# A change to a kernel

A Trainium2 kernel in Tile. Each change is traced through the code before it is run; then its result is given, and at the end why.

## The inputs

From the reference program:

~~~python
kernel_name = 'mk_cond_resid_d4_seqx_r4_20ee24'
~~~

The reference program's inputs, by name, type and shape:

~~~text
x: float32 [4, 512, 512]
cond_2048: float32 [4, 512]
L0_cond_W_emb: float32 [512, 1024]
L0_cond_b_emb: float32 [1024]
L0_cond_g_norm: float32 [512]
L0_cond_W_qkv: float32 [512, 1536]
L0_cond_g_q: float32 [32]
L0_cond_g_k: float32 [32]
L0_cond_W_out: float32 [512, 512]
L1_cond_W_ih: float32 [512, 1536]
L1_cond_W_hh: float32 [512, 1536]
L1_cond_b_ih: float32 [1536]
L1_cond_b_hh: float32 [1536]
L3_cond_b: float32 [512]
~~~

## The kernel

This version passes the check below. Parts that the changes do not touch are left out, as marked.

~~~python
from contextlib import ExitStack
import concourse.bass as bass
import concourse.tile as tile
from concourse import mybir
from concourse.masks import make_identity
F16 = mybir.dt.float16
F32 = mybir.dt.float32
I32 = mybir.dt.int32
AF = mybir.ActivationFunctionType
ALU = mybir.AluOpType
AX = mybir.AxisListType
ENG = mybir.EngineType
B, T, D, H = 4, 512, 512, 16
P = 128
NB = T // 32
EPS = 1e-6
WS = 256.0
IWS = 1.0 / WS
KS_SCALE = 32.0
PE_SLOT = 1550
SC_ = 225
SLOT0, NS0 = 1900, 40
OFF2 = 120
WARM = 384
GI_T = 2
PR0 = {k: (-180, 2) for k in ("LK", "S", "TP", "AV")}
PR0["RL"] = (-140, 0)
PR = dict(LX=(86, 0), XH=(-226, 0), Q=(-27, 0), R=(-389, 0), ON=(-294, 0),
          TO=(-110, 0), WO=(-65, 0), GI=(-82, 0), C1=(130, 0),
          TX=(130, 0), LK=(159, 1.1), S=(4, 4.8), TP=(52, 4.7), AV=(115, 2.6))
PR1 = dict(PR, ON=(305, 0), TO=(-313, 0), WO=(-28, 0), GI=(-131, 0),
           LK=(128, 0.3), S=(67, 5.1), TP=(100, 6.1), AV=(-432, 6.6))
COLS = {SC_: 384, 680: 256, 137: 64, 150: 128, 330: 128, 140: 256, 111: 256, 123: 256}
DVE_B, ACT_B, POOL_B = 1130, 1900, 3300
class Task:
    def __init__(self, name, deps=(), chunks=(), stages=(), acq=(), rel=(), settle=0, stage_lag=None, after=(), prio=0):
        self.name, self.deps, self.chunks, self.stages = name, list(deps), list(chunks), list(stages)
        self.acq, self.rel, self.settle = list(acq), list(rel), settle
        self.after = list(after)
        self.prio = prio
        self.ci = 0
        self.si = 0
        self.started = False
        self.pe_step = None
        self.next_stage = None
        self.done = None
        self.stage_lag = stage_lag or [1] * len(self.stages)
class Queue:
    def __init__(self, caps):
        self.free = dict(caps)
        self.pending = []
        self.step = 0
    def add(self, tasks):
        self.pending = sorted(self.pending + list(tasks), key=lambda t: t.prio)
    def _ready(self, t):
        return (all(d.done is not None and d.done <= self.step for d in t.deps)
                and all(d.started for d in t.after))
    def _start(self, t):
        if t.started:
            return True
        if not self._ready(t):
            return False
        need = {}
        for tag in t.acq:
            need[tag] = need.get(tag, 0) + 1
        if any(self.free[tag] < n for tag, n in need.items()):
            return False
        for tag in t.acq:
            self.free[tag] -= 1
        t.started = True
        return True
    def _finish_chunks(self, t):
        t.pe_step = self.step
        t.next_stage = self.step + (t.stage_lag[0] if t.stages else 0)
        if not t.stages:
            self._complete(t)
    def _complete(self, t):
        t.done = self.step + t.settle
        for tag in t.rel:
            self.free[tag] += 1
    def head(self, budget):
        left = dict(budget)
        for t in self.pending:
            if t.done is not None:
                continue
            if not t.chunks and not t.started and self._start(t):
                t.pe_step = self.step
                t.next_stage = self.step
                if not t.stages:
                    self._complete(t)
                    continue
            if t.started and t.ci >= len(t.chunks) and t.si < len(t.stages) and t.next_stage <= self.step:
                ops = t.stages[t.si]
                cost = {}
                for e, c, _ in ops:
                    cost[e] = cost.get(e, 0) + c
                if all(left.get(e, 1e9) >= c or left.get(e) == budget.get(e) for e, c in cost.items()):
                    for e, c, fn in ops:
                        if e in left:
                            left[e] -= c
                        fn()
                    t.si += 1
                    if t.si == len(t.stages):
                        self._complete(t)
                    else:
                        t.next_stage = self.step + t.stage_lag[t.si]
        self.pending = [t for t in self.pending if t.done is None]
    def pe(self, budget):
        left = budget
        self.cols = 0
        for t in self.pending:
            if t.done is not None or t.ci >= len(t.chunks):
                continue
            if not self._start(t):
                continue
            while t.ci < len(t.chunks) and t.chunks[t.ci][0] <= left:
                c, fn = t.chunks[t.ci]
                fn()
                left -= c
                self.cols += COLS.get(c, 512)
                t.ci += 1
            if t.ci == len(t.chunks):
                self._finish_chunks(t)
        self.pending = [t for t in self.pending if t.done is None]
        return budget - left
    def flush(self, until, budget=1e9, fill=None, hook={}):
        n = 0
        while not all(t.done is not None and t.done <= self.step for t in until):
            self.head({})
            used = self.pe(budget)
            if fill:
                fill(used)
            self.step += 1
            n += 1
            if n in hook:
                hook[n]()
            assert n < 10000, [t.name for t in until if t.done is None]
def body(ctx, tc, x, cond, W_emb, b_emb, g_norm, W_qkv, g_q, g_k, W_out, W_ih, W_hh, b_ih, b_hh, L3_b, out):
    nc = tc.nc
    PS = bass.MemoryType.PSUM
    cst = ctx.enter_context(tc.tile_pool(name="cst", bufs=1))
    drm = ctx.enter_context(tc.tile_pool(name="drm", bufs=1, space=bass.MemoryType.DRAM))
    pg = ctx.enter_context(tc.tile_pool(name="pg", bufs=1, space=PS))
    pb = ctx.enter_context(tc.tile_pool(name="pb", bufs=1, space=PS))
    X = pg.tile([P, 256], F32, name="X")
    NN = cst.tile([P, 16, 4], F32, name="N")
    Yb = pg.tile([P, 512], F32, name="Y")
    Y, idle = Yb[:, 0:128], Yb[:, 128:512]
    def pm(name):
        return pb.tile([P, 512], F32, name=name, tag="m", bufs=2)
    ident = cst.tile([P, P], F32, name="ident")
    make_identity(nc, ident)
    wsI = cst.tile([P, P], F32, name="wsI")
    nc.vector.tensor_scalar(wsI, ident, WS, 1.0, ALU.mult, ALU.mult)
    bones = cst.tile([P, 32], F32, name="bones")
    nc.vector.memset(bones, 0.0)
    nc.vector.tensor_reduce(bones[:, 0:4], ident.rearrange("p (q s) -> p q s", q=4), AX.X, ALU.add)
    def rowmask(n, sel):
        m = cst.tile([P, 1], F32, name=n)
        nc.vector.tensor_reduce(m, sel(ident.rearrange("p (q b s) -> p q b s", q=4, b=8)), AX.XY, ALU.add)
        return m
    mr = mz = rowmask("mr", lambda v: v[:, :, 0, :])
    mh, mn = rowmask("mh", lambda v: v[:, :, 0:4, 1]), rowmask("mn", lambda v: v[:, :, 0:4, 3])
    rows = cst.tile([34, P], F32, name="rows")
    VT = cst.tile([P, 34], F32, name="VT")
    gnT, beT, l3T = VT[:, 0:4], VT[:, 4:12], VT[:, 12:16]
    condT = VT[:, 16:32].rearrange("p (b j) -> p j b", j=4)
    gkk = cst.tile([P, 1], F32, name="gkk")
# ... lines 169 to 181 left out
    AC = cst.tile([P, 4, 4], F32, name="AC")
    SC = cst.tile([P, 4, 4], F32, name="SC")
    RS = cst.tile([P, NB], F32, name="RS")
    Whi = cst.tile([P, 4, 3, D], F16, name="Whi")
    Wlo = cst.tile([P, 4, 3, D], F16, name="Wlo")
    V = cst.tile([P, 16, D], F32, name="V")
    KH = cst.tile([P, 4, B, T], F16, name="KH")
    KL = cst.tile([P, 4, B, T], F16, name="KL")
    CB = cst.tile([P, 3, P], F32, name="CB")
    zz = cst.tile([P, 512], F16, name="zz")
    ZT = [cst.tile([P, 2, 16, 4], F32, name=f"ZT{i}") for i in range(2)]
    D0 = [cst.tile([P, 16, 2], F32, name=f"D0{i}") for i in range(2)]
    BX = [cst.tile([P, 4, 2, 4], F16, name=f"BX{i}") for i in range(2)]
    BY = [cst.tile([P, 4, 4, 4], F16, name=f"BY{i}") for i in range(2)]
# ... lines 196 to 200 left out
    def clear(n=1):
        for _ in range(n):
            nc.tensor.matmul(X, zz[:, 0:128], zz[:, 0:256], start=True, stop=True, skip_group_check=True)
    def keep_warm(n, to=None):
        for _ in range(n):
            nc.tensor.matmul(idle if to is None else to, zz[:, 0:128], zz[:, 0:384], start=to is not None, stop=True, skip_group_check=True)
    nc.tensor.matmul(Yb, zz[:, 0:128], zz, start=True, stop=True, skip_group_check=True)
    clear()
    XD = [drm.tile([P, 2, 4, B, P], F16, name=f"XD{k}") for k in range(4)]
    WD = {n: drm.tile([P, 2, 4, D], F16, name=f"WD{n}") for n in ("o", "q", "r", "z", "n")}
    GD = [drm.tile([4, B, 32, 3, P], F32, name=f"GD{i}") for i in range(NB)]
    def rsqrt_ops(dst, v, n, pool, e):
        y = pool.tile([P, n], F32, name="nw_y", tag=f"nwy{n}", bufs=2)
# ... lines 214 to 216 left out
        vh = pool.tile([P, n], F32, name="nw_v", tag=f"nwv{n}", bufs=2)
        e.tensor_scalar(vh, v, -0.5, 1.0, ALU.mult, ALU.mult)
        yield 1
        for it in range(3):
            t = pool.tile([P, n], F32, name="nw_t", tag=f"nwt{n}", bufs=2)
            e.tensor_tensor(t, y, y, ALU.mult)
            yield 1
            t2 = pool.tile([P, n], F32, name="nw_u", tag=f"nwu{n}", bufs=2)
            e.tensor_tensor(t2, t, vh, ALU.mult)
            yield 1
            o = dst if it == 2 else pool.tile([P, n], F32, name="nw_y", tag=f"nwy{n}", bufs=2)
            if e is nc.vector:
                e.scalar_tensor_tensor(o, t2, 1.5, y, ALU.add, ALU.mult)
            else:
                t3 = pool.tile([P, n], F32, name="nw_w", tag=f"nww{n}", bufs=2)
# ... lines 232 to 235 left out
    def rsqrt(*a):
        for _ in rsqrt_ops(*a):
            pass
    EARLY = ("rt", "qh", "ql", "sq", "rv", "rq", "mx", "nb", "ls", "rqs", "nrq")
    ear = ctx.enter_context(tc.tile_pool(name="ear", bufs=1))
    def at(name, shape, dt=F32, bufs=1, tag=None):
        return (ear if name in EARLY else att).tile(shape, dt, name=name, tag=tag or name, bufs=bufs)
    def x_rows(i):
        return x[:, 32 * i:32 * i + 32, :]
    def load_x(i):
        xb = at("xb", [P, D], bufs=3)
        nc.sync.dma_start(xb, x_rows(i))
        return xb
    def transpose4(dst, src, js=range(4)):
        for j in js:
            nc.tensor.transpose(dst[:, 128 * j:128 * j + 128], src[:, 128 * j:128 * j + 128], ident)
    def ab(t):
        return t.rearrange("p j b -> p (j b)").unsqueeze(2).to_broadcast([P, 16, 32])
    def lt(name, shape, dt=F32, bufs=1, tag=None):
        return lat.tile(shape, dt, name=name, tag=tag or name, bufs=bufs)
    WR = {}
    def load_w(n):
        WR[n] = lt(f"WR{n}", [P, 2, 4, D], F16)
        nc.sync.dma_start(WR[n], WD[n])
    X1, XN_, XT_ = {}, {}, {}
    last = dict(S=[], TP=[], R=[])
    q_ = Queue(dict(m=2, s=3, O=1, P=4, PT=4, xb=3, xhl=1, QS=3, q=1, o=1, gi=1, x1=3, L=3))
    def block_tasks(i):
        first, pre_q = i == 0, i < 2
        tl = []
        s = {}
        def add(name, h=0, **k):
            pr = (PR0, PR1)[i] if i < 2 else PR
            p, dp = pr[name[:2] if name[:2] in pr else name[0]]
            t = Task(name, prio=100 * i + p + dp * h + (OFF2 if i == 2 and p < 0 else 0), **k)
            tl.append(t)
            return t
        def ldx():
            s["xb"] = load_x(i)
        def ldxh(n):
            def f():
                if n == 0:
                    XN_[i // 4] = at("xhl", [P, 2, 4, B, P], F16)
                nc.sync.dma_start(XN_[i // 4][:, n // 4, n % 4], XD[i // 4][:, n // 4, n % 4])
            return f
        if not first:
            LX = add(f"LX{i}", acq=[] if pre_q else ["xb"], stages=[[("DMA", 0, ldx)]], settle=3)
        if i == 2 or (i > 2 and i % 4 == 0):
            XT_[i // 4] = add(f"XH{i}", deps=[XT_[i // 4 - 1]] if i > 2 else [], acq=["xhl"], stages=[[("DMA", 0, ldxh(n))] for n in range(8)], settle=4)
        def turn(dst, src, tag="m"):
            def piece(j):
                def f():
                    if j == 0:
                        s[dst] = pb.tile([P, 512], F32, name="pt_", tag=tag, bufs=2)
                    transpose4(s[dst], s[src], (j,))
                return f
            return [(150, piece(j)) for j in range(4)]
        MMS = [(a, w, k) for a, w in ((0, 0), (1, 0), (0, 1)) for k in range(4)]
        def qch(j, part):
            def f():
                if j == 0 and part == 0:
                    s["pq"] = pm("pq")
                for n in range(2 * part, 2 * part + 2):
                        a, wi, k = MMS[n]
                        xa = s[("xh", "xl")[a]] if pre_q else XN_[i // 4][:, a]
                        xa = xa[:, k, :, 32 * (i % 4):32 * (i % 4) + 32]
                        o = s["pq"][:, 128 * j:128 * j + 128].rearrange("p (b t) -> p b t", b=4)
                        nc.tensor.matmul(o, (s["wq"] if pre_q else WR["q"])[:, wi, k, 128 * j:128 * j + 128], xa, start=(n == 0), stop=(n == 11))
            return f
        def qs0():
            s["qh"] = at("qh", [P, 4, P], F16, bufs=3)
            s["sq"] = at("sq", [P, 4, P])
            f4 = s["pq"].rearrange("p (j t) -> p j t", j=4)
            nc.scalar.activation(s["qh"], f4, AF.Copy, scale=IWS)
            nc.scalar.activation(s["sq"], f4, AF.Square, scale=IWS)
        def qs1():
            s["ql"] = at("ql", [P, 4, P], F16, bufs=3)
            f4 = s["pq"].rearrange("p (j t) -> p j t", j=4)
            nc.vector.scalar_tensor_tensor(s["ql"], f4, IWS, s["qh"], ALU.mult, ALU.subtract)
        if not pre_q:
            Q = add(f"Q{i}", deps=[XT_[i // 4]] + last["R"], acq=["m", "q", "QS"], chunks=[(140, qch(j, u)) for j in range(4) for u in range(6)],
                    stages=[[("ACT", 960, qs0)], [("DVE", 600, qs1)]], rel=["m"] + (["xhl"] if i % 4 == 3 else []))
        def rch():
            s["pr"] = pm("pr")
            for b in range(B):
                nc.tensor.matmul(s["pr"][32 * b:32 * b + 32, 0:128].rearrange("p (j t) -> p j t", j=4), bones,
                                 s["sq"][:, :, 32 * b:32 * b + 32], start=True, stop=True, skip_group_check=True)
        def rs0():
# ... lines 324 to 331 left out
            s["rs"] = rq, v
            if not pre_q:
                s["nw"] = rsqrt_ops(rq, v, 16, ear, nc.gpsimd)
                for _ in range(6):
                    next(s["nw"])
        def rs2():
            for _ in s["nw"]:
                pass
            rs1()
        def rs1():
            rq = s["rs"][0]
            s["rqs"] = at("rqs", [P, 16], bufs=3)
            nc.gpsimd.tensor_scalar(s["rqs"], rq, 1.0 / KS_SCALE, 1.0, ALU.mult, ALU.mult)
            s["nrq"] = at("nrq", [P, 16], bufs=3)
            nc.gpsimd.tensor_scalar(s["nrq"], rq, -1.0 / KS_SCALE, 1.0, ALU.mult, ALU.mult)
        if pre_q:
            R = Task(f"R{i}")
            R.started, R.done = True, 0
            for tag in ("xb", "QS", "L"):
                q_.free[tag] -= 1
        else:
            R = add(f"R{i}", deps=[Q], acq=["m", "L"], chunks=[(330, rch)], stages=[[("DVE", 410, rs0), ("Pool", 1300, lambda: None)], [("Pool", 2000, rs2)]], rel=["m", "q"], settle=1)
        last["R"] = [R]
        s["ks"], s["PX"], s["PT"] = {}, {}, {}
        STask = {}
        TPs = {}
        AVs = {}
        prev_av = None
        def sch(j, q, u):
            def f():
                if u == 0:
                    for r in (q, q + 1):
                        s[("s", j, r)] = pb.tile([P, 512], F32, name="ps", tag="s", bufs=3)
                x_, k_ = (("qh", KH), ("qh", KL), ("ql", KH))[u]
                for b in range(B):
                    for r in (q, q + 1):
                        R_ = slice(32 * r, 32 * r + 32)
                        nc.tensor.matmul(s[("s", j, r)][32 * b:32 * b + 32, :], s[x_][R_, j, 32 * b:32 * b + 32], k_[R_, j, b, :],
                                         start=(u == 0), stop=(u == 2), skip_group_check=True)
            return f
        def smax(j, q):
            def f():
                h = 4 * j + q
                nc.vector.tensor_reduce(s["mx"][:, h:h + 1], s[("s", j, q)], AX.X, ALU.max)
                (nc.vector if first else nc.gpsimd).tensor_tensor(s["nb"][:, h:h + 1], s["mx"][:, h:h + 1], s["nrq"][:, h:h + 1], ALU.mult)
            return f
        def sexp(j, q):
            def f():
                h = 4 * j + q
                pe_ = at("PX", [P, D], bufs=4)
                s["PX"][h] = pe_
                nc.scalar.activation(pe_, s[("s", j, q)], AF.Exp, bias=s["nb"][:, h:h + 1], scale=s["rqs"][:, h:h + 1],
                                     accum_out=s["ls"][:, h:h + 1])
            return f
        def tpch(h, ps=False):
            def piece(j):
                def f():
                    if j == 0:
                        s[("pt", h)] = pb.tile([P, 512], F32, name="ptp", tag="s" if ps else "m", bufs=3 if ps else 2)
                    transpose4(s[("pt", h)], s["PX"][h], (j,))
                return f
            return [(150, piece(j)) for j in range(4)]
        def tps(h):
            def f():
                s["PT"][h] = at("PT", [P, 4, P], bufs=4)
                pt_ = s["PT"][h].rearrange("p k t -> p (k t)")
                if first and h % 2:
                    nc.vector.tensor_copy(pt_, s[("pt", h)])
                else:
                    nc.scalar.activation(pt_, s[("pt", h)], AF.Copy)
            return f
        def avch(h, kt):
            def f():
                if h == 0 and kt == 0:
                    s["po"] = pb.tile([P, 512], F32, name="po", tag="O", bufs=1)
                for b in range(B):
                    nc.tensor.matmul(s["po"][32 * b:32 * b + 32, 32 * h:32 * h + 32],
                                     s["PT"][h][:, kt, 32 * b:32 * b + 32], V[:, 4 * b + kt, 32 * h:32 * h + 32],
                                     start=(kt == 0), stop=(kt == 3), skip_group_check=True)
            return f
        for j in range(4):
            for q in range(4):
                h = 4 * j + q
                if q % 2 == 0:
                    SP = add(f"SP{i}.{h}", h, deps=[R], acq=["s", "s", "P", "P"], after=last["S"], chunks=[(SC_, sch(j, q, u)) for u in range(3)], settle=1)
                    last["S"] = [SP]
                STask[h] = add(f"S{i}.{h}", h, deps=[SP],
                               stages=[[("DVE", 600, smax(j, q)), ("Pool", 150, lambda: None)], [("ACT", 720, sexp(j, q))]],
                               rel=["s"], settle=int(first))
                TPs[h] = add(f"TP{i}.{h}", h, deps=[STask[h]], after=last["TP"], acq=["m", "PT"], chunks=tpch(h),
                             stages=[[("ACT", 490, tps(h))]], rel=["m", "P"], settle=int(first))
                last["TP"] = [TPs[h]]
                dep = [TPs[h]] + ([prev_av] if prev_av else [])
                AVs[h] = add(f"AV{i}.{h}", h, deps=dep, chunks=[(137, avch(h, kt)) for kt in range(4)],
                             acq=["O"] if h == 0 else [], rel=["PT"])
                prev_av = AVs[h]
        def recip():
            s["rl"] = at("rl", [P, 16])
            nc.vector.reciprocal(s["rl"], s["ls"])
        def on():
            recip()
            rl = s["rl"]
            s["o"] = at("o", [P, D])
            nc.vector.tensor_tensor(s["o"].rearrange("p (h d) -> p h d", h=16), s["po"].rearrange("p (h d) -> p h d", h=16),
                                    rl.unsqueeze(2).to_broadcast([P, 16, 32]), ALU.mult)
        def tos():
            s["oh"] = at("oh", [P, 4, P], F16, tag="x1h")
            s["ol"] = at("ol", [P, 4, P], F16, tag="x1l")
            of = s["oh"].rearrange("p j t -> p (j t)")
            nc.scalar.activation(of, s["pto"], AF.Copy)
        def tos1():
            nc.vector.tensor_tensor(s["ol"].rearrange("p j t -> p (j t)"), s["pto"], s["oh"].rearrange("p j t -> p (j t)"), ALU.subtract)
        def resid(dst, j, start):
            J = slice(128 * j, 128 * j + 128)
            nc.tensor.matmul(dst[:, J], s["xb"][:, J], wsI, start=start, stop=False)
            nc.tensor.matmul(dst[:, J], s["o"][:, J], wsI, start=False, stop=False)
        def woch(j, part):
            def f():
                if j == 0 and part < 0:
                    s["pw"] = pm("pw")
                if part < 0:
                    resid(s["pw"], j, True)
                for n in range(max(2 * part, 0), 2 * part + 2):
                        a, wi, k = MMS[n]
                        xa = ("oh", "ol")[a]
                        nc.tensor.matmul(s["pw"][:, 128 * j:128 * j + 128], WR["o"][:, wi, k, 128 * j:128 * j + 128],
                                         s[xa][:, k, :], start=False, stop=(n == 11))
            return f
        def wos():
            X1[i] = lt("x1", [P, D], bufs=3)
            s["x1h"] = at("x1h", [P, 4, P], F16)
            nc.scalar.activation(s["x1h"].rearrange("p j t -> p (j t)"), s["pw"], AF.Copy, scale=IWS)
            nc.scalar.activation(X1[i], s["pw"], AF.Copy, scale=IWS)
        def wos1():
            s["x1l"] = at("x1l", [P, 4, P], F16)
            nc.vector.scalar_tensor_tensor(s["x1l"].rearrange("p j t -> p (j t)"), s["pw"], IWS,
                                           s["x1h"].rearrange("p j t -> p (j t)"), ALU.mult, ALU.subtract)
        def chain():
            ON = add(f"ON{i}", deps=[AVs[15]], acq=["o"], stages=[[("DVE", 800, on)]], stage_lag=[1], rel=["O", "QS", "L"])
            TO = add(f"TO{i}", deps=[ON], acq=["m"], chunks=turn("pto", "o"), stages=[[("ACT", 480, tos)], [("DVE", 600, tos1)]], rel=["m"], settle=1)
            WO = add(f"WO{i}", deps=[TO, LX], acq=["m", "x1"], chunks=[(680 if u < 0 else 111, woch(j, u)) for j in range(4) for u in range(-1, 6)],
                     stages=[[("ACT", 960, wos)], [("DVE", 600, wos1)]], rel=["m", "xb", "o"], settle=1)
            gis = []
            for g, n in enumerate("rzn"):
                def gch(g, n, part):
                    def f():
                        if part == 0:
                            s["pgi" + n] = pm("pgi")
                        c = slice(256 * (part // 12), 256 * (part // 12) + 256)
                        a, wi, k = MMS[part % 12]
                        nc.tensor.matmul(s["pgi" + n][:, c], s[("x1h", "x1l")[a]][:, k, :], WR[n][:, wi, k, c],
                                         start=(part % 12 == 0), stop=(part % 12 == 11))
                    return f
                def gst(g, n):
                    def f():
                        gs = at("gs", [P, 4, P])
                        pj = "p (j q s) -> p q j s"
                        nc.scalar.activation(gs.rearrange("p q (j s) -> p q j s", j=4), s["pgi" + n].rearrange(pj, j=4, q=4), AF.Copy)
                        nc.sync.dma_start(GD[i][:, :, :, g, :].rearrange("q b t c -> (b t) q c"), gs)
                    return f
                gis.append(add(f"GI{i}{n}", deps=[WO], acq=["m", "gi"], chunks=[(123, gch(g, n, p)) for p in range(24)],
                               stages=[[("ACT", 480, gst(g, n))]], rel=["m", "gi"], settle=1))
        if first:
            add("RL0", deps=[STask[15]], stages=[[("DVE", 170, recip)]])
        else:
            chain()
        if not pre_q:
            return tl
        def qall(w, XHL):
            def f():
                s["wq"], (s["xh"], s["xl"]) = w, XHL[0]
                for j in range(4):
                    for u in range(6):
                        qch(j, u)()
            return f
        def qst():
            qs0()
            qs1()
        def tail(nx, ahead):
            J = [slice(128 * j, 128 * j + 128) for j in range(4)]
# ... lines 512 to 529 left out
            for h in range(3):
                for _, fn in nx["tp"](h, True):
                    fn()
                nx["tps"](h)()
            q_.add(ahead)
            q_.flush(ahead)
            X1[i] = lt("x1", [P, D], bufs=3)
            xh, xl = at("x1h", [P, 4, P], F16), at("x1l", [P, 4, P], F16)
            def wo(j):
                resid(pw, j, True)
                for n, (a, wi, k) in enumerate(MMS[:4] + MMS[8:] + MMS[4:8]):
                    nc.tensor.matmul(pw[:, J[j]], WR["o"][:, wi, k, J[j]], (oh, ol)[a][:, k, :], start=False, stop=(n == 11))
            def x1(j):
                nc.scalar.activation(xh[:, j], pw[:, J[j]], AF.Copy, scale=IWS)
                nc.vector.scalar_tensor_tensor(xl[:, j], pw[:, J[j]], IWS, xh[:, j], ALU.mult, ALU.subtract)
                nc.scalar.activation(X1[i][:, J[j]], pw[:, J[j]], AF.Copy, scale=IWS)
            pg = {}
            def gik(k):
                for n in "rzn":
                    if k == 0:
                        pg[n] = pm("pgn") if n == "n" else pb.tile([P, 512], F32, name="pgi" + n, tag="s", bufs=3)
                    for m, (xa, wi) in enumerate(((xh, 0), (xl, 0), (xh, 1))):
                        nc.tensor.matmul(pg[n], xa[:, k, :], WR[n][:, wi, k, :], start=(k == 0 and m == 0), stop=(k == 3 and m == 2))
            def av(h):
                for kt in range(4):
                    nx["av"](h, kt)()
# ... lines 556 to 572 left out
            for g, n in enumerate("rzn"):
# ... lines 574 to 579 left out
                nc.sync.dma_start(GD[i][:, :, :, g, :].rearrange("q b t c -> (b t) q c"), gs[n])
            for tag in ("QS", "L", "xb"):
                q_.free[tag] += 1
            q_.free["x1"] -= 1
            q_.free["P"] += 3
            for n in range(3):
                for t in nx["heads"][n]:
                    t.started, t.done, t.ci = True, q_.step, len(t.chunks)
            return gs
        return dict(tasks=tl, q=qall, qs=qst, r=rch, rs=rs0, rsn=lambda: rsqrt_ops(*s["rs"], 16, ear, nc.vector),
                    rs1=rs1, tail=tail if first else None, tp=tpch, tps=tps, av=avch, heads=[(TPs[h], AVs[h]) for h in range(16)])
    bts = [block_tasks(0), block_tasks(1)]
    need = {i: bts[i]["tasks"] for i in range(2)}
    with ExitStack() as pre_ctx:
        pre = pre_ctx.enter_context(tc.tile_pool(name="pre", bufs=1))
        pre_ctx.enter_context(tc.manual_schedule(engines={ENG.PE, ENG.DVE, ENG.Activation, ENG.Pool, ENG.SP}))
        def pt(name, shape, dt=F32, bufs=1, tag=None):
            return pre.tile(shape, dt, name=name, tag=tag or name, bufs=bufs)
        def stage(src):
            w = pt("wst", [P, 2, D], bufs=5)
            nc.sync.dma_start(w, src)
            return w
        def rows_k(w, c0, k):
            return w[128 * k:128 * k + 128, c0:c0 + 1024].rearrange("p (g c) -> p g c", g=2)
        def rows_2k(w, c0, m):
            return w[256 * m:256 * m + 256, c0:c0 + 512].rearrange("(k p) c -> p k c", p=P)
        XS = {}
        def load_xp(i):
            XS[i] = pt("xp", [P, D], bufs=8)
            nc.sync.dma_start(XS[i], x_rows(i))
        for i in range(4):
            load_xp(i)
        WE = [V[:, 2 * k:2 * k + 2, :] for k in range(4)]
# ... lines 613 to 616 left out
        def scale_shift():
            pss = pb.tile([P, 512], F32, name="pss", tag="O", bufs=1)
# ... lines 619 to 626 left out
            pst = pb.tile([P, 512], F32, name="pst", tag="O", bufs=1)
# ... lines 628 to 637 left out
        def x_sq(kt, c):
            if c == 0:
                sq_[kt] = pt("ssq", [P, 4], bufs=2)
            junk = pt("junk", [P, D])
            nc.scalar.activation(junk, XS[4 * kt + c], AF.Square, accum_out=sq_[kt][:, c:c + 1])
        gens = []
        def run_gens(n=100):
            for _ in range(n):
                for ge in list(gens):
                    if next(ge, 0) == 0:
                        gens.remove(ge)
        def x_newton(kt):
            v = pt("ssv", [P, 4], bufs=2)
            nc.vector.tensor_scalar(v, sq_[kt], 1.0 / D, EPS, ALU.mult, ALU.add)
            gens.append(rsqrt_ops(RS[:, 4 * kt:4 * kt + 4], v, 4, pre, nc.vector))
        YS, PY, XN, XHL = {}, {}, {}, {}
        def x_y(i):
            YS[i] = XS[i]
            nc.scalar.activation(YS[i], XS[i], AF.Copy, scale=RS[:, i:i + 1])
        def x_t(i, tag=None):
            PY[i] = pb.tile([P, 512], F32, name="py", tag=tag, bufs=3 if tag == "s" else 1) if tag else pm("py")
            transpose4(PY[i], YS[i])
        def x_n(i, e):
            kt = i // 4
            if i % 4 == 0:
                XHL[kt] = (pt("XH", [P, 4, B, P], F16, bufs=2), pt("XL", [P, 4, B, P], F16, bufs=2))
            XN[i] = pt("xnp", [P, D], bufs=4)
            xn = XN[i].rearrange("p (a t) -> p a t", t=32)
            nc.vector.tensor_tensor(xn, PY[i].rearrange("p (a t) -> p a t", t=32), ab(AC), ALU.mult)
            if e:
                x_s(i, e)
        def x_s(i, e):
            xn = XN[i].rearrange("p (a t) -> p a t", t=32)
            e.tensor_tensor(xn, xn, ab(SC), ALU.add)
        def x_hl(i, e):
            kt, c = i // 4, i % 4
            xm4 = XN[i].rearrange("p (j b t) -> p j b t", j=4, b=4)
            XH, XL = XHL[kt]
            nc.scalar.activation(XH[:, :, :, 32 * c:32 * c + 32], xm4, AF.Copy)
            e.tensor_tensor(XL[:, :, :, 32 * c:32 * c + 32], xm4, XH[:, :, :, 32 * c:32 * c + 32], ALU.subtract)
        def x_store(kt):
            for a in range(2):
                nc.sync.dma_start(XD[kt][:, a], XHL[kt][a])
# ... lines 681 to 686 left out
        WKV = pt("WKV", [P, 2, 4, 2, D], F16)
        for i in range(4, 8):
            load_xp(i)
        def kv_split(k):
            nc.scalar.activation(WKV[:, 0, k], W4[k], AF.Copy, scale=WS)
            nc.vector.scalar_tensor_tensor(WKV[:, 1, k], W4[k], WS, WKV[:, 0, k], ALU.mult, ALU.subtract)
# ... lines 693 to 709 left out
        def half(n, src, c0, m):
            def f(w):
                if n == "q":
                    o = wq[:, :, 2 * m:2 * m + 2]
                else:
                    o = pt("wsp", [P, 2, 2, D], F16, bufs=2)
                nc.scalar.activation(o[:, 0], w, AF.Copy, scale=WS)
                nc.vector.scalar_tensor_tensor(o[:, 1], w, WS, o[:, 0], ALU.mult, ALU.subtract)
                if n == "q":
                    return [(WD[n][:, :, 2 * m + k, :], o[:, :, k]) for k in range(2)]
                return [(WD[n][:, :, 2 * m:2 * m + 2, :], o)]
            return rows_2k(src, c0, m), f
        def ih(gates, k, scale):
            def f(w):
                o = pt("wsp", [P, 2, 2, D], F16, bufs=2)
                nc.scalar.activation(o[:, 0], w, AF.Copy, scale=scale)
                nc.vector.scalar_tensor_tensor(o[:, 1], w, scale, o[:, 0], ALU.mult, ALU.subtract)
                if len(gates) == 2:
                    return [(WD[g][:, :, k, :], o[:, :, u, :]) for u, g in enumerate(gates)]
                return [(WD[gates][:, :, 2 * k:2 * k + 2, :], o)]
            return (rows_k(W_ih, 0, k) if len(gates) == 2 else rows_2k(W_ih, 1024, k)), f
        def hh(g, k):
            def f(w):
                ks = slice(k, k + 1) if g == 0 else slice(2 * k, 2 * k + 2)
                gs = slice(0, 2) if g == 0 else slice(2, 3)
                hi, lo = (v[:, ks, gs].rearrange("p k g c -> p (k g) c") for v in (Whi, Wlo))
                nc.scalar.activation(hi, w, AF.Copy, scale=WS)
                nc.vector.scalar_tensor_tensor(lo, w, WS, hi, ALU.mult, ALU.subtract)
                return []
            return (rows_k(W_hh, 0, k) if g == 0 else rows_2k(W_hh, 1024, k)), f
        def gate_bias(g):
            def f(w):
                for qq in range(4):
                    r = slice(32 * qq, 32 * qq + 32)
                    c = CB[r, (0, 1, 2)[g], :]
                    v = [w[r, u].rearrange("p (j q s) -> p q j s", j=4, q=4)[:, qq] for u in range(2)]
                    c4, s4 = c.rearrange("p (j s) -> p j s", j=4), pt("cbs", [P, P])[r, :]
                    m = (mr, mz, mn)[g][r]
                    e = nc.gpsimd
                    e.tensor_tensor(s4.rearrange("p (j s) -> p j s", j=4), v[0], v[1], ALU.add)
                    if g == 2:
                        e.tensor_tensor(s4.rearrange("p (j s) -> p j s", j=4), s4.rearrange("p (j s) -> p j s", j=4), v[0], ALU.add)
                    e.tensor_scalar(s4, s4, m, WS, ALU.mult, ALU.mult)
                    if g == 2:
                        h4 = pt("cbh", [P, P])[r, :]
                        e.tensor_scalar(h4.rearrange("p (j s) -> p j s", j=4), v[1], mh[r], WS, ALU.mult, ALU.mult)
                        e.tensor_tensor(s4, s4, h4, ALU.add)
                    if g == 1 and False:
                        e.tensor_tensor(c, c, s4, ALU.add)
                    else:
                        e.tensor_scalar(c, s4, 1.0, 1.0, ALU.mult, ALU.mult)
                return []
# ... lines 762 to 766 left out
        def later_load(n):
            src = later[n][0]
            if not isinstance(src, int):
                return stage(src)
            w = pt("wst", [P, 2, D], bufs=5)
            for u, srcv in enumerate((b_ih, b_hh)):
                nc.sync.dma_start(w[:, u], srcv[512 * src:512 * src + 512].unsqueeze(0).to_broadcast([P, 512]))
            return w
# ... lines 775 to 777 left out
        def proj(v, kt, b):
            p = pb.tile([P, 512], F32, name="pkv", tag="s", bufs=3)
            XH, XL = XHL[kt]
            n = 0
            for k in range(4):
                for (xa, wi) in ((XH, 0), (XL, 0), (XH, 1)):
                    nc.tensor.matmul(p, xa[:, k, b, :], WKV[:, wi, k, v, :], start=(n == 0), stop=(n == 11))
                    n += 1
            return p
        def k_evac(p, kt, b):
            def f():
                if b == 0:
                    KV4[kt] = pt("kv4", [P, 4, 16], bufs=2)
                kr = pt("Kr", [P, D], bufs=7)
                KV4[kt, b] = kr
                nc.scalar.activation(kr, p, AF.Copy, scale=IWS)
                sk = pt("sk", [P, D], bufs=2)
                nc.scalar.activation(sk, p, AF.Square, scale=IWS)
                KV4[kt, b, "s"] = sk
            return f
        def k_red(kt, b):
            def f():
                nc.vector.tensor_reduce(KV4[kt][:, b], KV4[kt, b, "s"].rearrange("p (h d) -> p h d", h=16), AX.X, ALU.add)
            return f
        def k_newton(kt):
            def f():
                kw = pt("kw", [P, 64], bufs=1)
                nc.vector.tensor_scalar(kw, KV4[kt].rearrange("p b h -> p (b h)"), 1.0 / 32, EPS, ALU.mult, ALU.add)
                rk = pt("rk", [P, 64], bufs=2)
                gens.append(rsqrt_ops(rk, kw, 64, pre, nc.vector))
                KV4[kt, "r"] = rk
            return f
        def k_norm(kt, b):
            def f():
                kn = pt("kn", [P, D], bufs=2)
                KV4[kt, b, "n"] = kn
                nc.vector.tensor_tensor(kn.rearrange("p (h d) -> p h d", h=16),
                                        KV4[kt, b].rearrange("p (h d) -> p h d", h=16),
                                        KV4[kt, "r"][:, 16 * b:16 * b + 16].unsqueeze(2).to_broadcast([P, 16, 32]), ALU.mult)
            return f
        def k_t(kt, b):
            def f():
                KV4[kt, b, "t"] = pm("pkt")
                transpose4(KV4[kt, b, "t"], KV4[kt, b, "n"])
            return f
        def k_out(kt, b):
            def f():
                p3 = KV4[kt, b, "t"].rearrange("p (j t) -> p j t", j=4)
                c = slice(128 * kt, 128 * kt + 128)
                nc.scalar.activation(KH[:, :, b, c], p3, AF.Copy, scale=gkk)
                nc.vector.scalar_tensor_tensor(KL[:, :, b, c], p3, gkk, KH[:, :, b, c], ALU.mult, ALU.subtract)
            return f
        def v_evac(p, kt, b):
            def f():
                nc.scalar.activation(V[:, 4 * b + kt, :], p, AF.Copy, scale=IWS)
            return f
        def on(d, g, *fs):
            d[g].extend(fs)
        on(vec, 3, lambda: x_store(0))
        ORDER = [(v, kt, b) for kts in ((0,), (1,), (2, 3)) for v in range(2) for kt in kts for b in range(4)]
        KPOS = (0, 8, 16, 20)
# ... lines 839 to 871 left out
        LW, ST = {}, {}
        slots = [g for g in range(2, 32) if g not in (5, 6, 13, 14, 21, 22, 25, 26)]
        for n in range(len(later)):
            def comp(n=n):
                ST[n] = later[n][1](LW[n])
            def store(n=n):
                for dst, o in ST[n]:
                    nc.sync.dma_start(dst, o)
            def load(n=n):
                LW[n] = later_load(n)
# ... lines 882 to 885 left out
        for g in range(33):
            p = proj(*ORDER[g]) if g < 32 else None
            if ev:
                ev()
            for fn in vec[g]:
                fn()
                run_gens(2)
            run_gens()
            for fn in tr[g]:
                fn()
            if g < 32:
                v, kt, b = ORDER[g]
                ev = (v_evac if v else k_evac)(p, kt, b)
    att = ctx.enter_context(tc.tile_pool(name="att", bufs=1, reuse_waits="tile"))
    lat = ctx.enter_context(tc.tile_pool(name="lat", bufs=1, reuse_waits="tile"))
    def scan_constants():
        for g in G:
            for u in range(4):
                nc.gpsimd.tensor_scalar(g[:, u], CB, 1.0, 1.0, ALU.mult, ALU.mult)
        nc.gpsimd.memset(x2b[0][:, :, 0:6], 0.0)
        for v, c in ((sel, slice(4, 8)), (selY, slice(2, 16, 4))):
            nc.gpsimd.memset(v, 0.0)
            nc.gpsimd.tensor_scalar(v[:, :, c], ident.rearrange("p (b t) -> p t b", b=4)[:, 0:2, :], 1.0, 1.0,
                                    ALU.mult, ALU.mult)
    sel, selY = lt("sel", [P, 2, 8]), lt("selY", [P, 2, 16])
    G = [lt(f"G{i}", [P, 4, 3, P]) for i in range(2)]
    x2b = [lt(f"x2b{i}", [P, 16, 38]) for i in range(2)]
    VC, VU, VM = lt("VC", [P, 4, 7]), lt("VU", [P, 4, 4]), lt("VM", [P, 4, 4])
    with tc.manual_schedule(engines={ENG.PE, ENG.DVE, ENG.Activation, ENG.Pool, ENG.SP}):
        ahead = [t for t in need[1] if t.name in ("SP1.0", "S1.0", "S1.1", "SP1.2", "S1.2")]
        late = [t for t in need[1] if t.name == "S1.3"]
        need[1] = [t for t in need[1] if t not in ahead + late]
        q_.add(need[0] + ahead)
        q_.flush(need[0] + ahead, 1700, lambda used: keep_warm(max(0, int((1050 - used) / 160))), {8: scan_constants})
        gs0 = bts[0]["tail"](bts[1], late)
    for i in range(1, NB):
        if i > 1:
            need[i] = block_tasks(i)
        q_.add(need[i])
    wk = ctx.enter_context(tc.tile_pool(name="wk", bufs=3))
    def load_g(c):
        g, i, t0_ = G[c % 2], c // 8, 4 * (c % 8)
        for qq in range(4):
            nc.sync.dma_start(g[32 * qq + 4:32 * qq + 8, :, 0:2, :], GD[i][qq, :, t0_:t0_ + 4, 0:2, :])
            nc.sync.dma_start(g[32 * qq + 2:32 * qq + 18:4, :, 2, :], GD[i][qq, :, t0_:t0_ + 4, 2, :])
    f = lambda a: a.rearrange("p a k -> p (a k)")
    def seed_first(t, y):
        for qq in range(4 - 4 * y):
            r = 32 * qq
            nc.tensor.matmul(X[r:r + 32, :], ident[:, r:r + 32], CB[:, 0:2].rearrange("p g c -> p (g c)"), start=True, stop=True, skip_group_check=True)
        for qq in range(4 - 4 * y):
            r = 32 * qq
            for g, n in enumerate("rz"):
                nc.tensor.matmul(X[r:r + 8, 128 * g:128 * g + 128], sel[:, t],
                                 gs0[n][:, qq, :], start=False, stop=True, skip_group_check=True)
        for qq in range(4 * y):
            r = 32 * qq
            nc.tensor.matmul(Y[r:r + 32, :], ident[:, r:r + 32], CB[:, 2], start=True, stop=True, skip_group_check=True)
        for qq in range(4 * y):
            r = 32 * qq
            nc.tensor.matmul(Y[r:r + 16, :], selY[:, t], gs0["n"][:, qq, :], start=False, stop=True,
                             skip_group_check=True)
    def seedX(t):
        nc.scalar.activation(X.rearrange("p (g c) -> p g c", g=2), G[(t // 4) % 2][:, t % 4, 0:2, :], AF.Copy)
    def seedY(t):
        nc.scalar.activation(Y, G[(t // 4) % 2][:, t % 4, 2, :], AF.Copy)
    def prep(A, HS, t):
        Bx, By = BX[t % 2], BY[t % 2].rearrange("p k b s -> p (k b) s")
        h4, a4 = (v[:, :, 1].rearrange("p (k b) -> p k b", k=4) for v in (HS, A))
        two = lambda v: v[:, :, 1].unsqueeze(2).to_broadcast([P, 16, 2])
        nc.vector.tensor_tensor(Bx[:, :, 0], h4, a4, ALU.subtract)
        nc.gpsimd.tensor_tensor(By[:, :, 1:3], two(HS), two(A), ALU.subtract)
        nc.scalar.activation(Bx[:, :, 1], a4, AF.Copy)
        nc.scalar.activation(By[:, :, 0:4:3], two(A), AF.Copy)
        HH = wk.tile([P, 16], F32, name="HH", tag="HH")
        nc.gpsimd.tensor_scalar(HH, HS[:, :, 1], 0.5, 1.0, ALU.mult, ALU.mult)
        return Bx, BY[t % 2], HH
    def taps_():
        e = nc.gpsimd
        e.tensor_scalar(VU, condT, 1.0, 1.0, ALU.mult, ALU.mult)
        e.tensor_scalar(VU[:, :, 3], condT[:, :, 3], 1.0, 1.0, ALU.mult, ALU.add)
        e.memset(VC, 0.0)
        for k in range(4):
            e.tensor_tensor(VM, VU, VU[:, :, k:k + 1].to_broadcast([P, 4, 4]), ALU.mult)
            e.tensor_tensor(VC[:, :, k:k + 4], VC[:, :, k:k + 4], VM, ALU.add)
    def conv_tasks(i):
        s = {}
        a = x2b[i % 2]
        def f1(jp):
            if jp == 0:
                s["x4"] = lt("x4", [P, D])
            for j in (2 * jp, 2 * jp + 1):
                nc.scalar.activation(s["x4"][:, 128 * j:128 * j + 128].rearrange("p (b t) -> p b t", b=4), a[:, 4 * j:4 * j + 4, 0:32],
                                     AF.Identity, scale=VC[:, j, 0:1], bias=l3T[:, j:j + 1])
        def tap(k, jp, js=None):
            def g():
                x4 = s["x4"].rearrange("p (a t) -> p a t", t=32)
                for j in js or (2 * jp, 2 * jp + 1):
                    J = slice(4 * j, 4 * j + 4)
                    nc.vector.scalar_tensor_tensor(x4[:, J, :], a[:, J, k:k + 32], VC[:, j, k:k + 1], x4[:, J, :], ALU.mult, ALU.add)
            return g
        def tap_p(k, j):
            def g():
                tm = lt("tm", [P, 4, 32], bufs=2)
                o = s["x4"].rearrange("p (a t) -> p a t", t=32)[:, 4 * j:4 * j + 4, :]
                nc.gpsimd.tensor_scalar(tm, a[:, 4 * j:4 * j + 4, k:k + 32], VC[:, j, k:k + 1], 1.0, ALU.mult, ALU.mult)
                nc.gpsimd.tensor_tensor(o, tm, o, ALU.add)
            return g
        C1 = Task(f"C1{i}", prio=100 * i + PR["C1"][0],
                  stages=[[("ACT", 700, lambda jp=jp: f1(jp))] for jp in range(2)] + ([
                      [("Pool", 900, tap_p(k, j))] + ([("DVE", 526, tap(k, 0))] if j == 2 else []) for k in range(1, 7) for j in (2, 3)] if i < NB - 1 else [
                      [("Pool", 900, tap_p(k, 3)), ("DVE", 526, tap(k, 0)), ("DVE", 300, tap(k, 1, (2,)))] for k in range(1, 7)]),
                  acq=["cv"], rel=["x1"])
        def toc(j):
            def f():
                if j == 0:
                    s["px4"] = pm("px4")
                transpose4(s["px4"], s["x4"], (j,))
            return f
        def tos():
            ob = lt("ob", [P, D], tag="x4")
            nc.scalar.activation(ob, s["px4"], AF.Copy)
            nc.sync.dma_start(out[:, 32 * i:32 * i + 32, :], ob)
        TX = Task(f"TX{i}", prio=100 * i + PR["TX"][0], deps=[C1], acq=["m"], chunks=[(150, toc(j)) for j in range(4)], stages=[[("ACT", 480, tos)]], rel=["m", "cv"])
        return [C1, TX]
    q_.free["cv"] = 1
    CT = {}
    load_g(0)
    HS = wk.tile([P, 16, 2], F32, name="HS", tag="HS")
    nc.vector.memset(HS, 0.0)
    nc.vector.tensor_copy(HS[:, :, 1].rearrange("p (j b) -> p j b", j=4), condT)
    A = wk.tile([P, 16, 2], F16, name="A", tag="A")
    nc.vector.tensor_copy(A, HS)
    with tc.manual_schedule(engines={ENG.PE, ENG.DVE, ENG.Activation, ENG.Pool, ENG.SP}):
# ... lines 1020 to 1022 left out
        for t in range(T):
            i = t // 32
            zt, d0 = ZT[t % 2], D0[t % 2]
            if t % 32 == 0:
                if i == 0:
                    taps_()
                else:
                    q_.flush(CT.get(i - 2, []))
                    CT[i - 1] = conv_tasks(i - 1)
                    q_.add(CT[i - 1])
            if t % 4 == 0 and t + 4 < T:
                due = t // 4 + 1
            if due and due % 8 == 0 and (t % 4 == GI_T or all(u.done is not None and u.done <= q_.step for u in need[due // 8])):
                q_.flush(need[due // 8])
                load_g(due)
                due = None
            elif due and due % 8:
                load_g(due)
                due = None
            q_.head(dict(DVE=DVE_B, ACT=ACT_B, Pool=POOL_B))
            def mm(dst, lhs, M, W, k, cols):
                for qq in range(4):
                    nc.tensor.matmul(dst[32 * qq:32 * qq + M, :], lhs, W[:, k, cols].rearrange("p g (j q s) -> p q g j s", j=4, q=4)[:, qq], start=False, stop=True,
                                     skip_group_check=True)
            for k in range(4):
# ... lines 1048 to 1056 left out
            TX = wk.tile([P, 8, 32], F32, name="TX", tag="TX", bufs=1)
            nc.vector.transpose(TX.rearrange("p a r -> p (a r)"), X)
            S = wk.tile([P, 64], F32, name="S", tag="S", bufs=1)[:, 0:32]
# ... lines 1060 to 1064 left out
            D1 = wk.tile([P, 16, 2], F32, name="D1", tag="D1")
            An = wk.tile([P, 16, 2], F16, name="A", tag="A")
            HSn = wk.tile([P, 16, 2], F32, name="HS", tag="HS")
            TY = wk.tile([P, 2, 4, 4, 4], F32, name="TY", tag="TY", bufs=2)
# ... lines 1069 to 1071 left out
            nc.vector.scalar_tensor_tensor(D1[:, :, 1], zt[:, 1, :, 2], 1.0, HH, ALU.add, ALU.mult)
            if 1 < t + 1 < T:
                seedY(t + 1)
            if t == 0:
                seed_first(1, 0)
                seed_first(1, 1)
            q_.pe(SLOT0 if t < NS0 else PE_SLOT)
            keep_warm(-(-(WARM - q_.cols) // 384), pm("warm")[:, 0:384] if q_.free["m"] else None)
            nc.vector.tensor_tensor_scan(f(An), f(d0), f(D1), 0.0, ALU.mult, ALU.add)
            nc.vector.tensor_tensor_scan(f(HSn), f(d0), f(D1), 0.0, ALU.mult, ALU.add)
            A, HS = An, HSn
            if t + 1 < T:
                Bx, By, HH = prep(A, HS, t + 1)
            nc.gpsimd.tensor_tensor(x2b[i % 2][:, :, 6 + t % 32], X1[i].rearrange("p (a t) -> p a t", t=32)[:, :, t % 32], HS[:, :, 1], ALU.add)
            if t % 32 == 31 and i + 1 < NB:
                nc.gpsimd.tensor_scalar(x2b[(i + 1) % 2][:, :, 0:6], x2b[i % 2][:, :, 32:38], 1.0, 1.0, ALU.mult, ALU.mult)
            q_.step += 1
        ct = conv_tasks(NB - 1)
        q_.add(ct)
        q_.flush(ct)
_INS = ["x", "cond_2048", "L0_cond_W_emb", "L0_cond_b_emb", "L0_cond_g_norm", "L0_cond_W_qkv", "L0_cond_g_q",
        "L0_cond_g_k", "L0_cond_W_out", "L1_cond_W_ih", "L1_cond_W_hh", "L1_cond_b_ih", "L1_cond_b_hh", "L3_cond_b"]
def kernel(**inputs):
# ... lines 1095 to 1099 left out
    args = [nc.dram_tensor(f"in_{n}_dram", a.shape, mybir.dt.from_np(a.dtype), kind="ExternalInput").ap()
            for n, a in arrays.items()]
    args.append(nc.dram_tensor("out_0_dram", (B, T, D), F32, kind="ExternalOutput").ap())
    with tile.TileContext(nc) as tc:
        with ExitStack() as ctx:
            body(ctx, tc, *args)
    if not nc.is_finalized():
        nc.finalize()
    r = run_bass_kernel_spmd(nc, [{f"in_{n}_dram": a for n, a in arrays.items()}], core_ids=[0])
    return r.results[0]["out_0_dram"]
~~~

## The check

Each version is built for the chip and then run in the instruction-level simulator with its race detector on. The run must end, and the outputs must be finite and agree with the reference within bounds. A version can fail by a data race, a semaphore race, a deadlock, NaN or inf, wrong values, a read of memory that it has not written, or a refusal by the build. The simulator fills memory that was never written with NaN and refuses most reads of bytes that still belong to an earlier tile. Tile gives a tile its slot at its first write; tiles of one tag take their slots in the order in which the code first writes them, while other ready work may be reordered; a deadlock over slots is found when the kernel is built. The race detector takes semaphore waits and drains, with what follows from them, as order. Queue order serves between TensorE's matmuls and transposes, except in the row-tile case below; on another engine it does not order a compute instruction's write after an earlier compute instruction's read, whatever the distance. It also counts as data races, when nothing orders them, two engines on one PSUM bank and 32-partition quadrant, reads included; two matmuls from different row tiles of one tiling mode into one bank and quadrant; and two Pool instructions in which different Q7 cores both read or both write the same 16 partitions, the cores being counted from each operand's start partition. A wait on an engine's compute instruction covers its earlier compute instructions. Most reads of SBUF or PSUM bytes last written under another tensor's name are refused, padding included.

## Change 1, to the kernel above

~~~diff
--- before.py
+++ after.py
@@ -31,6 +31,8 @@
 PR1 = dict(PR, ON=(305, 0), TO=(-313, 0), WO=(-28, 0), GI=(-131, 0),
            LK=(128, 0.3), S=(67, 5.1), TP=(100, 6.1), AV=(-432, 6.6))
 COLS = {SC_: 384, 680: 256, 137: 64, 150: 128, 330: 128, 140: 256, 111: 256, 123: 256}
+INS = {SC_: 16, 137: 16, 680: 8, 330: 16, 111: 4}
+PE_INS, PART, INS0, NS1 = 76, 750, 110, 64
 DVE_B, ACT_B, POOL_B = 1130, 1900, 3300
 class Task:
     def __init__(self, name, deps=(), chunks=(), stages=(), acq=(), rel=(), settle=0, stage_lag=None, after=(), prio=0):
@@ -105,22 +107,28 @@
                     else:
                         t.next_stage = self.step + t.stage_lag[t.si]
         self.pending = [t for t in self.pending if t.done is None]
-    def pe(self, budget):
+    def pe(self, budget, ins=1e9, parts=(1e9,)):
         left = budget
         self.cols = 0
-        for t in self.pending:
-            if t.done is not None or t.ci >= len(t.chunks):
-                continue
-            if not self._start(t):
-                continue
-            while t.ci < len(t.chunks) and t.chunks[t.ci][0] <= left:
-                c, fn = t.chunks[t.ci]
-                fn()
-                left -= c
-                self.cols += COLS.get(c, 512)
-                t.ci += 1
-            if t.ci == len(t.chunks):
-                self._finish_chunks(t)
+        for part in parts:
+            for t in self.pending:
+                if t.done is not None or t.ci >= len(t.chunks):
+                    continue
+                if not self._start(t):
+                    continue
+                turn = part if t.name[0] in "GWQ" else 1e9
+                while t.ci < len(t.chunks):
+                    c, fn = t.chunks[t.ci]
+                    if c > min(left, turn) or INS.get(c, 2) > ins:
+                        break
+                    fn()
+                    left -= c
+                    turn -= c
+                    ins -= INS.get(c, 2)
+                    self.cols += COLS.get(c, 512)
+                    t.ci += 1
+                if t.ci == len(t.chunks):
+                    self._finish_chunks(t)
         self.pending = [t for t in self.pending if t.done is None]
         return budget - left
     def flush(self, until, budget=1e9, fill=None, hook={}):
@@ -259,6 +267,7 @@
         nc.sync.dma_start(WR[n], WD[n])
     X1, XN_, XT_ = {}, {}, {}
     last = dict(S=[], TP=[], R=[])
+    mid = {}
     q_ = Queue(dict(m=2, s=3, O=1, P=4, PT=4, xb=3, xhl=1, QS=3, q=1, o=1, gi=1, x1=3, L=3))
     def block_tasks(i):
         first, pre_q = i == 0, i < 2
@@ -313,7 +322,7 @@
             f4 = s["pq"].rearrange("p (j t) -> p j t", j=4)
             nc.vector.scalar_tensor_tensor(s["ql"], f4, IWS, s["qh"], ALU.mult, ALU.subtract)
         if not pre_q:
-            Q = add(f"Q{i}", deps=[XT_[i // 4]] + last["R"], acq=["m", "q", "QS"], chunks=[(140, qch(j, u)) for j in range(4) for u in range(6)],
+            Q = add(f"Q{i}", deps=[XT_[i // 4]] + last["R"], after=mid.get(i - 2, []), acq=["m", "q", "QS"], chunks=[(140, qch(j, u)) for j in range(4) for u in range(6)],
                     stages=[[("ACT", 960, qs0)], [("DVE", 600, qs1)]], rel=["m"] + (["xhl"] if i % 4 == 3 else []))
         def rch():
             s["pr"] = pm("pr")
@@ -421,6 +430,8 @@
                 TPs[h] = add(f"TP{i}.{h}", h, deps=[STask[h]], after=last["TP"], acq=["m", "PT"], chunks=tpch(h),
                              stages=[[("ACT", 490, tps(h))]], rel=["m", "P"], settle=int(first))
                 last["TP"] = [TPs[h]]
+                if i and h == 14:
+                    mid[i] = [TPs[h]]
                 dep = [TPs[h]] + ([prev_av] if prev_av else [])
                 AVs[h] = add(f"AV{i}.{h}", h, deps=dep, chunks=[(137, avch(h, kt)) for kt in range(4)],
                              acq=["O"] if h == 0 else [], rel=["PT"])
@@ -993,7 +1004,7 @@
             return g
         C1 = Task(f"C1{i}", prio=100 * i + PR["C1"][0],
                   stages=[[("ACT", 700, lambda jp=jp: f1(jp))] for jp in range(2)] + ([
-                      [("Pool", 900, tap_p(k, j))] + ([("DVE", 526, tap(k, 0))] if j == 2 else []) for k in range(1, 7) for j in (2, 3)] if i < NB - 1 else [
+                      [("Pool", 900, tap_p(k, j))] for k in range(1, 7) for j in range(4)] if i < NB - 1 else [
                       [("Pool", 900, tap_p(k, 3)), ("DVE", 526, tap(k, 0)), ("DVE", 300, tap(k, 1, (2,)))] for k in range(1, 7)]),
                   acq=["cv"], rel=["x1"])
         def toc(j):
@@ -1075,7 +1086,7 @@
             if t == 0:
                 seed_first(1, 0)
                 seed_first(1, 1)
-            q_.pe(SLOT0 if t < NS0 else PE_SLOT)
+            q_.pe(SLOT0 if t < NS0 else PE_SLOT, INS0 if t < NS1 else PE_INS, (PART, 1e9))
             keep_warm(-(-(WARM - q_.cols) // 384), pm("warm")[:, 0:384] if q_.free["m"] else None)
             nc.vector.tensor_tensor_scan(f(An), f(d0), f(D1), 0.0, ALU.mult, ALU.add)
             nc.vector.tensor_tensor_scan(f(HSn), f(d0), f(D1), 0.0, ALU.mult, ALU.add)
~~~

### Trace

1. Hunks in order.
 - `INS`, `PE_INS, PART, INS0, NS1`: Python constants only.
 - `Queue.pe`: gains an instruction budget `ins` and passes `parts`. Tasks whose name starts with G, W or Q get at most `part` per pass. It alters PE emission order, and so the order in which tags m, s, O are written.
 - `mid = {}`: a dict.
 - `Q{i}`: gains `after=mid.get(i - 2, [])`. It touches tags m, q, QS and xhl in time only.
 - `mid[i] = [TPs[h]]` at h = 14, for i ≥ 1.
 - `C1`: for i < NB-1 all 24 taps go to Pool, one per stage. It touches `x4`, `tm`, `x2b`, `VC`, and the x1 and cv tokens.
 - The call `q_.pe(SLOT0 ..., INS0 if t < NS1 else PE_INS, (PART, 1e9))`.

2. `INS` against the matmul counts.
 - `sch`: 4 b × 2 r × 2 row bands are written as `for b`, `for r in (q, q + 1)`, which is 8 matmuls, counted as 16. `avch` issues 4, counted 16. `rch` issues 4, counted 16. The part<0 `woch` chunk issues `resid` (2) plus two, counted 8. The 111 chunks issue 2, counted 4.
 - The counts look doubled or quadrupled. Perhaps fp32 passes are weighted, but they are only budgets, so the computed values do not rest on them. The largest value, 16, is below 76, so no chunk is barred for ever.

3. Can `pe` run a chunk twice or finish a task twice?
 - Pass 1 finishes a task and calls `_finish_chunks`, leaving `t.ci == len(t.chunks)`. Pass 2 meets `t.ci >= len(t.chunks)` and skips it. A task without chunks is skipped the same way.
 - `self.pending` is rebuilt only after both passes, and `fn()` does not alter it.
 - `flush` calls `self.pe(budget)`, so it gets one pass, `turn` 1e9 and unlimited `ins`, which is the old behaviour. Closed.

4. Can the second pass break PSUM groups or slot order?
 - Chunks of one task still run in index order. The groups of one `pq` or `pw` bank are opened one column range after another: chunk j ends with `stop=(n == 11)` before j+1 starts, so no open group is cleared.
 - Two tasks interleave only in different m tiles, and `m=2` matches `bufs=2`.
 - m is released by `_complete` after stages, which happens in `head`, never between passes. What can be freed between passes is PT, by AV, which has no stages. A TP started in pass 2 takes that token, but its tile is first written in `tps`, a later `head`, after the AV matmuls were emitted. SP has no stages and no rel.
 - `S` keeps `s` until `sexp`. Closed by the token lists.

5. `mid`: can Q wait for ever?
 - i = 2 gives `mid.get(0, [])`, empty because `if i and h == 14` skips block 0. i = 3 waits for TP1.14 to be started. `block_tasks(1)` ran earlier, so the entry exists. The last, i = 15, waits for TP13.14.
 - `_ready` tests `all(d.started for d in t.after)`, and Q takes no token before that.
 - TP(i-2).14 needs SP(i-2), PT, m and R(i-2). R(i-2) needs L, released by ON(i-5), and none of these needs Q(i).
 - XH4 needs xhl from Q3, and Q3 needs TP1.14. No cycle. Closed.

6. Q delayed or stretched: `qh` has bufs 3, with token QS released at ON. `sq` has bufs 1 and is covered by `q`, released by R. `XN_` has token xhl, released by the Q with `i % 4 == 3` at its completion. Slower Q holds tokens longer and never drops one early.

7. C1 on Pool.
 - `tap_p(k, j)` writes `tm` (bufs 2), then `nc.gpsimd.tensor_tensor(o, tm, o, ALU.add)`. All operands are SBUF and span 128 partitions, so each Q7 core stays on its own 16 partitions. The three-dimensional shapes `[P, 4, 32]` agree. `VC[:, j, k:k + 1]` is a [P,1] scalar, used already for j = 2, 3.
 - `x4` is first written by `f1` on ACT for all j in stages 0 and 1, before any tap. Tile orders ACT's write, Pool's update and the PE transposes. Formerly DVE did j = 0, 1; now no DVE access remains there in these blocks.
 - For k = 1 to 6 the new list covers j = 0 to 3: 24 taps, each exactly once. The old list covered j = 2, 3 on Pool and `tap(k, 0)` with its (0, 1) on DVE: the same set. Any difference in rounding is at fp32 level only.

8. C1 lasts longer: 2 + 24 = 26 stages against 14, one per step.
 - It is added at t = 32i and would end near t = 32i + 26 if Pool's 3300 allows: R costs 1300 or 2000, S 150 and a tap 900, so a tap usually fits.
 - If late, `q_.flush(CT.get(i - 2, []))` runs before `x2b[i % 2]` gets its scan writes, except the six carry columns. Those are written at t % 32 == 31 of the previous block, one step before the flush. CT[i-2] was added at the start of block i-1, so 31 steps had passed. A tap with k < 6 emitted after that write would read new columns among 0:6 as old ones.
 - Does it fit? C1 needs about 26 `head` calls, and flushes inside the block also call `head`. Up to about 5 skipped steps fit in 31.
 - Pool skip cases: R stage 1 (1300) leaves 2000 and stage 2 (2000) leaves 1300; with a single S at 150, 900 fits both times. Two S would need DVE 1200 > 1130, so at most one S stage 0 runs per step. R costs at most one stage per step. C1 also needs `cv`, freed by TX of the previous block, which has its own steps before the next add or is flushed. The taps therefore fit, and C1 closes around step 26 to 28 before the carry write.

9. x1 is released later. WO(i) takes x1 after C1(i-3), now near 32(i-2)+26, which is 32i − 38. The deadline is the flush of `need[i]` near 32i − 2. The flush itself must not need an unfinished C1: that flush also runs `head({})`, where `left.get(e, 1e9)` makes every cost fit, so C1 would advance. No token deadlock.

10. Slower GI and the shared tag: `s["oh"]` and `s["x1h"]` share tag x1h with bufs 1.
 - Could `tos` of block i+1 be emitted while GI(i) matmuls still have to read `x1h`? ACT would then wait for a PE instruction behind scan matmuls that need ACT, a cycle. The `o` token is released by WO, so it does not cover GI.
 - Count from AV(i).15 at step τ: ON at τ+1, TO stages at τ+2 and τ+3, WO from τ+4 over about 8 steps at 750, done near τ+14. Then three GIs of 6 chunks a step (4 steps each) have their last chunk near τ+25, sooner with pass 2.
 - Block i+1 before ON(i+1): 16 heads at about 1485 each less a few ahead (PT and P caps 4), plus Q(i+2) and R(i+2) at 3690: near 23,700. Available in those steps: about 800 each beside GI and WO, 1550 otherwise, about 24,000 before fragmentation. ON and TO add two or three steps. TP also has just one m while GI holds the other, and none while Q holds it too, which slows the heads and hands the remainder to GI in pass 2.
 - So GI(i) is emitted before `tos`(i+1) by a small margin in this estimate. It is not proved by a token.

11. `rs0`, parts of `tail` and the start of the loop are left out; the diff does not alter them. Seeds, scan and DMA loads are unchanged, and `load_g` still follows `q_.flush(need[due // 8])`.

12. Weighing: scheduler logic, tokens, taps and operands all close. The riskiest point is the x1h tag with throttled GI, a build deadlock if the margin of step 10 were lost; the closing argument there is the priority of GI in both passes and the m cap. The second is the carry columns of `x2b` with 26 stages in 31 steps. Neither is shown to fail, so the forecast is a pass with deadlock as the chief alternative.

Verdict before the run: it passes the check (chance of passing: 71 in 100).

### Result

The version passed the check. It also gave the right result on a Trainium2 chip.

## Why change 1 passed

A near version deadlocked:

~~~text
DeadlockException: Deadlock detected!
Tile oh_54125 (needed by I-54127, InstActivation from kernel.py::449) is waiting for a slot of tag 'x1h' of pool 'att' (bufs=1); all of that tag's slots are held by x1h_54018.
Tile pgi_54157 (needed by I-54158, InstMatmult from kernel.py::490) is waiting for a slot of tag 'm' of pool 'pb' (bufs=2); all of that tag's slots are held by pgi_54128, pt__54052.
If the tiles on a line above must be live at the same time, raise bufs= for their tag or give some of them another tag.
  line 1111, in kernel: with tile.TileContext(nc) as tc:
~~~

From that version to this one:

~~~diff
--- before.py
+++ after.py
@@ -18,5 +18,5 @@
 IWS = 1.0 / WS
 KS_SCALE = 32.0
-PE_SLOT = 1450
+PE_SLOT = 1550
 SC_ = 225
 SLOT0, NS0 = 1900, 40
@@ -33,5 +33,5 @@
 COLS = {SC_: 384, 680: 256, 137: 64, 150: 128, 330: 128, 140: 256, 111: 256, 123: 256}
 INS = {SC_: 16, 137: 16, 680: 8, 330: 16, 111: 4}
-PE_INS, PART = 84, 500
+PE_INS, PART, INS0, NS1 = 76, 750, 110, 64
 DVE_B, ACT_B, POOL_B = 1130, 1900, 3300
 class Task:
@@ -268,4 +268,5 @@
     X1, XN_, XT_ = {}, {}, {}
     last = dict(S=[], TP=[], R=[])
+    mid = {}
     q_ = Queue(dict(m=2, s=3, O=1, P=4, PT=4, xb=3, xhl=1, QS=3, q=1, o=1, gi=1, x1=3, L=3))
     def block_tasks(i):
@@ -322,5 +323,5 @@
             nc.vector.scalar_tensor_tensor(s["ql"], f4, IWS, s["qh"], ALU.mult, ALU.subtract)
         if not pre_q:
-            Q = add(f"Q{i}", deps=[XT_[i // 4]] + last["R"], acq=["m", "q", "QS"], chunks=[(140, qch(j, u)) for j in range(4) for u in range(6)],
+            Q = add(f"Q{i}", deps=[XT_[i // 4]] + last["R"], after=mid.get(i - 2, []), acq=["m", "q", "QS"], chunks=[(140, qch(j, u)) for j in range(4) for u in range(6)],
                     stages=[[("ACT", 960, qs0)], [("DVE", 600, qs1)]], rel=["m"] + (["xhl"] if i % 4 == 3 else []))
         def rch():
@@ -430,4 +431,6 @@
                              stages=[[("ACT", 490, tps(h))]], rel=["m", "P"], settle=int(first))
                 last["TP"] = [TPs[h]]
+                if i and h == 14:
+                    mid[i] = [TPs[h]]
                 dep = [TPs[h]] + ([prev_av] if prev_av else [])
                 AVs[h] = add(f"AV{i}.{h}", h, deps=dep, chunks=[(137, avch(h, kt)) for kt in range(4)],
@@ -1084,5 +1087,5 @@
                 seed_first(1, 0)
                 seed_first(1, 1)
-            q_.pe(SLOT0 if t < NS0 else PE_SLOT, PE_INS, (PART, 1e9))
+            q_.pe(SLOT0 if t < NS0 else PE_SLOT, INS0 if t < NS1 else PE_INS, (PART, 1e9))
             keep_warm(-(-(WARM - q_.cols) // 384), pm("warm")[:, 0:384] if q_.free["m"] else None)
             nc.vector.tensor_tensor_scan(f(An), f(d0), f(D1), 0.0, ALU.mult, ALU.add)
~~~

The weakest place is tag `x1h` in pool `att`. `s["oh"]` is allocated with `tag="x1h"` and one buffer, and `s["x1h"]` of the previous block uses the same slot until its last `gch` matmul. No token covers this: `o` is returned by WO, before GI. Only emission order does; it is kept safe when every GI of one block is emitted before `tos` of the next.

The near version lost that order. `oh_54125` waits for `x1h_54018`. `pgi_54157` waits for `m`, whose slots are `pgi_54128` and `pt__54052`. Those are likely the previous block's GI tiles and the new block's TO tile. The reads that empty both `m` slots likely stand at or behind the blocked `oh` activation: `tos1` on DVE needs `oh`, and the GI copy comes later on ACT.

There `PART` was 500, which lets a GI run four chunks of 123 in the first pass, so 24 chunks take six steps where the second pass adds none. At 750 it runs six, so four steps. `PE_SLOT` rose from 1450 to 1550, and `after=mid.get(i - 2, [])` keeps Q out until `TP` 14 of block i-2 has started. From step 64 on the instruction budget fell from 84 to 76, which slows the next block's heads; before that it rose to 110 (`INS0`). Which edit sufficed alone is not run.

The deciding rule, slot reuse within a tag, comes from the code and the message; the schedule gives a margin and no guarantee.

The trace in hindsight. Step 10 decided it, naming the near version's tag and the wait of ACT on PE. It closed only by a rough estimate, and left out `PE_INS`: a head costs 24 + 8 + 64 = 96 units against 76 per step. The message routes the cycle through tag `m`, not the scan matmuls.
Step 2 is false: "4 b × 2 r × 2 row bands" should be 4 × 2 = 8, and "plus two" should be none, since `range(max(2 * part, 0), 2 * part + 2)` is empty at part -1.
Step 8 is false: "Up to about 5 skipped steps fit in 31"; `head` runs 32 times before the carry write, so six fit.
The result settles the doubts over `x1h` and the carry columns for this schedule.

To carry over. When a change throttles emission of some tasks in a hand-built schedule, list tags shared across blocks that no token guards, such as `x1h` here, and count whether the old tile's last reader is still emitted before the new tile's first write.
